# A change to a kernel

A Trainium2 kernel in raw Bass. Each change is traced through the code before it is run; then its result is given, and at the end why.

## The inputs

From the reference program:

~~~python
kernel_name = 'mk_conv_seq_d2_conv_nchw384_r4_aada41'
~~~

The reference program's inputs, by name, type and shape:

~~~text
x: float32 [32, 96, 32, 32]
L0_conv_key_v_input_reduction: float32 [32, 96, 32, 32]
L0_conv_wq: float32 [256, 96]
L0_conv_sq: float32 [256]
L0_conv_bq: float32 [256]
L0_conv_wkv: float32 [32, 96]
L0_conv_skv: float32 [32]
L0_conv_bkv: float32 [32]
L0_conv_wp: float32 [96, 256]
L0_conv_sp: float32 [96]
L0_conv_bp: float32 [96]
L0_conv_w1: float32 [384, 96]
L0_conv_s1: float32 [384]
L0_conv_b1: float32 [384]
L0_conv_wdw: float32 [384, 1, 3, 3]
L0_conv_bdw: float32 [384]
L0_conv_w2: float32 [96, 384]
L0_conv_s2: float32 [96]
L0_conv_b2: float32 [96]
L1_conv_g1: float32 [96]
L1_conv_b1: float32 [96]
L1_conv_Wc: float32 [96, 16, 3, 3]
L1_conv_g2: float32 [96]
L1_conv_b2: float32 [96]
L1_conv_w_fc1: float32 [96, 384]
L1_conv_b_fc1: float32 [384]
L1_conv_w_fc2: float32 [384, 96]
L1_conv_b_fc2: float32 [96]
~~~

## The kernel

This version passes the check below. Parts that the changes do not touch are left out, as marked.

~~~python
import numpy as np
from contextlib import ExitStack
import concourse.bass as bass
from concourse import mybir
F32, F16, BF16 = mybir.dt.float32, mybir.dt.float16, mybir.dt.bfloat16
ALU, ACT, AX = mybir.AluOpType, mybir.ActivationFunctionType, mybir.AxisListType
NIMG, CH, HW = 32, 96, 32
GROUPS, GC = 6, 16
PX, PY = 4, 2
AR, AC = HW // PY, HW // PX
BR, BC = AR + 1, AC + 1
CHUNK = 4
A_COLS, B_COLS = CHUNK * AR * AC, CHUNK * BR * BC
ITERS = 25
# ... lines 15 to 17 left out
NB_A, NB_B = AR * AC, BR * BC
RING = 3
OUTSIDE = 2.0 ** 36
def nnmf(nc, Wc, x_dram, h_dram):
    ctx = ExitStack()
    with ctx:
        sb = lambda n, s, d=F32: ctx.enter_context(nc.sbuf_tensor("nn_" + n, s, d))
        sem = lambda n: ctx.enter_context(nc.semaphore("nn_" + n))
        wsum = sb("wsum", [128, GROUPS]); wrec = sb("wrec", [128, GROUPS])
        w1 = sb("w1", [128, 2, 2, 2, GROUPS, 128], F16)
        w2 = sb("w2", [128, 2, 2, 2, GROUPS, 128], F16)
        ident = sb("ident", [128, 128], F16)
        blk = sb("blk", [128, 8, GC])
        hf = [sb(f"hf{u}", [128, GROUPS, A_COLS]) for u in (0, 1)]
        wz1 = sb("wz1", [128, 3, GROUPS, 128], F16)
        wz2 = sb("wz2", [128, 3, GROUPS, 128], F16)
        hh = [sb(f"hh{u}", [128, GROUPS, CHUNK, BR, AC], F16) for u in (0, 1)]
        z1 = [sb(f"z1{u}", [128, GROUPS, A_COLS], F16) for u in (0, 1)]
        z2 = [sb(f"z2{u}", [128, GROUPS, CHUNK, BR, AC], F16) for u in (0, 1)]
        zn = sb("zn", [128, 2, GROUPS, CHUNK, BR, BC], F16)
        zn1, zn2 = zn[:, 0], zn[:, 1]
        hl = [sb(f"hl{u}", [128, GROUPS, A_COLS], F16) for u in (0, 1)]
        xs = [sb(f"xs{u}", [128, GROUPS, CHUNK, NB_B]) for u in (0, 1)]
        nh_flat = sb("nh", [128, GROUPS * B_COLS], F16)
        nl_flat = sb("nl", [128, GROUPS * B_COLS], F16)
        nh, nl = (t[:, :].rearrange("p (g i r c) -> p g i r c", g=GROUPS, i=CHUNK, r=BR) for t in (nh_flat, nl_flat))
        taps = lambda t: t.rearrange("p (g c s x) -> p g c s x", g=GROUPS, c=GC, s=4)
        n_taps = GROUPS * GC * 4 * 3
        wraw = taps(nl_flat[:, 0:2 * n_taps].bitcast(F32))
        whi, wlo = taps(nh_flat[:, 0:n_taps]), taps(nh_flat[:, n_taps:2 * n_taps])
        yy = [sb(f"yy{i}", [128, B_COLS]) for i in range(RING)]
        low_c = sb("low_c", [128, 2])
        acc = [sb(f"acc{u}", [128, A_COLS]) for u in (0, 1)]
        sc, sy, sr = (sb(n, [128, A_COLS]) for n in ("sc", "sy", "sr"))
        P1 = [ctx.enter_context(nc.psum_tensor(f"nn_P1{i}", [128, 2, 512], F32)) for i in range(2)]
# ... lines 53 to 76 stand in the diff
            return bank.bitcast(F16)[:, 0:512]
        hi16 = np.float16(H_SCALE / CH)
        hi, lo = (float(np.array([v, v], np.float16).view(np.float32)[0]) for v in (hi16, H_SCALE / CH - float(hi16)))
        start_hh = lambda e, c: e.memset(hh[c][:, :, :, 0:AR].bitcast(F32), hi)
        start_hl = lambda e, c: e.memset(hl[c][:, :, :].bitcast(F32), lo)
        def start_z1(e, c):
            e.memset(z1[c][0:64, :, :].bitcast(F32), hi)
            return e.memset(z1[c][64:128, :, :].bitcast(F32), lo)
        def start_z2(e, c):
            e.memset(z2[c][0:64, :, :, 1:BR].bitcast(F32), hi)
            return e.memset(z2[c][64:128, :, :, 0:AR].bitcast(F32), hi)
# ... lines 88 to 98 stand in the diff
            sp.wait_ge(zeroed, 1)
            for g in range(GROUPS):
                sp.dma_start(wraw[0:16, g, :, 0:3, :], Wc[16 * g:16 * g + 16]).then_inc(w_loaded, 16)
            sp.wait_ge(w_loaded, 16 * GROUPS)
            rows = lambda p, y: wraw[p:p + 16, :, :, y:y + 3, :].rearrange("p g c s x -> p (g c) (s x)")
            for x in range(PX):
# ... lines 105 to 166 stand in the diff
                pair(sp, j, True)
# ... lines 168 to 175 stand in the diff
            pool.wait_ge(mask_step, 1)
            pool.affine_select(out=ident[:, :], in_=ident[:, :], compare_op=ALU.not_equal, fill=1.0, base=0,
                               pattern=[[-1, 128]], channel_multiplier=1).then_inc(id_done, 1)
            pool.memset(blk[:, :, :], 1.0 / H_SCALE).then_inc(mask_step, 1)
            pool.wait_ge(mask_step, 2)
            pool.affine_select(out=blk[:, :, :], in_=blk[:, :, :], compare_op=ALU.is_ge, fill=0.0, base=0,
# ... lines 182 to 218 stand in the diff
                e.wait_ge(zeroed, 4)
                for c in (0, 1):
                    start_hh(e, c)
                    start_hl(e, c).then_inc(h_init_pool, 1)
                for c in (0, 1):
                    start = e.memset(hf[c][:, :, :], H_SCALE / CH)
                start.then_inc(h_init_pool, 1)
            schedule(pool, first, slot, last)
        @block.scalar
        def _(act):
            act.preload_act_table_set("natural_log_exp_and_others")
            act.wait_ge(zeroed, 2)
            def logarithm(e, k, s, depth):
                n = 6 * s
                e.wait_ge(weighed, n + k + 1)
# ... lines 234 to 255 stand in the diff
            def log_sum(e, s):
                e.wait_ge(s_clamp, s)
                e.activation(sy[:, :], sc[:, :], ACT.Ln, bias=low_c[:, 1:2]).then_inc(s_log, 1)
# ... lines 259 to 285 stand in the diff
                exp_sum(e, s)
            schedule(act, lambda e, j: None, slot, last)
        @block.vector
        def _(dve):
            dve.memset(wraw[:, :, :, :, :], 0.0).then_inc(zeroed, 1)
            dve.memset(w1[:, :, :, :, :, :].bitcast(F32), 0.0)
            dve.memset(low_c[:, 0:1], -S_LOW)
            dve.memset(low_c[:, 1:2], S_LOW).then_inc(zeroed, 1)
            for u in (0, 1):
                dve.memset(hh[u][:, :, :, :, :].bitcast(F32), 0.0)
                dve.memset(z2[u][:, :, :, :, :].bitcast(F32), 0.0).then_inc(zeroed, 1)
            dve.wait_ge(w_loaded, 16 * (GROUPS + PX * PY - 1))
            wf = wraw[:, :, :, :, :].rearrange("p g c s x -> p g (c s x)")
            fl = wraw[:, :, :, :, :].rearrange("p g c s x -> p (g c s x)")
            dve.scalar_tensor_tensor(fl, fl, -1.0, fl, ALU.mult, ALU.max).then_inc(w_step, 1)
            dve.wait_ge(w_step, 1)
            dve.tensor_reduce(wsum[:, :], wf, AX.X, ALU.add).then_inc(w_step, 1)
            dve.wait_ge(w_step, 2)
            dve.tensor_scalar(wsum[:, :], wsum[:, :], EPS, 1.0 / W_SCALE, ALU.max, ALU.mult).then_inc(w_step, 1)
# ... lines 305 to 307 left out
            for g in range(GROUPS):
                dve.tensor_scalar(wf[:, g, :], wf[:, g, :], wrec[:, g:g + 1], None, ALU.mult).then_inc(w_step, 1)
            dve.wait_ge(w_step, 4 + GROUPS)
            fh, fo = (t[:, :, :, :, :].rearrange("p g c s x -> p (g c s x)") for t in (whi, wlo))
            dve.tensor_copy(fh, fl).then_inc(w_step, 1)
            dve.wait_ge(w_step, 5 + GROUPS)
            dve.tensor_tensor(fo, fl, fh, ALU.subtract).then_inc(w_step, 1)
            dve.wait_ge(w_step, 6 + GROUPS)
            for part, src in enumerate((whi, wlo)):
                for b in (0, 1):
                    for xa in range(PX):
                        for xb in range(PX):
                            kx = 2 + xb - 4 * b - xa
                            if 0 <= kx <= 2:
                                q = slice(32 * xa, 32 * xa + 32)
                                for a in (0, 1):
                                    s0 = 2 - 2 * a
                                    dve.tensor_copy(
                                        w1[q, part, a, b, :, :].rearrange("p g (x y c) -> p g x y c", x=4, y=2)[:, :, xb],
                                        src[q, :, :, s0:s0 + 2, kx].rearrange("p g c s -> p g s c")).then_inc(w_placed, 1)
            for q in range(12):
                dve.wait_ge(w_turned, q + 1)
# ... lines 330 to 335 stand in the diff
                    dve.tensor_copy(z[far, a, :, :], w[near, 0, a, 1, :, :]).then_inc(w_packed, 1)
                dve.tensor_copy(z[0:64, 2, :, :], w[near, 1, 0, 1, :, :]).then_inc(w_packed, 1)
                dve.tensor_copy(z[64:128, 2, :, :], w[near, 1, 1, 1, :, :]).then_inc(w_packed, 1)
            def update(e, c, g, d):
                e.wait_ge(ratio, 6 * d + g + 1)
                e.tensor_tensor(hf[c][:, g, :], P2[g % 3][:, :], hf[c][:, g, :], ALU.mult).then_inc(h_raw, 1)
            def last_add(e, c, s):
# ... lines 343 to 413 stand in the diff
            pe.wait_ge(w_placed, 48)
            pe.wait_ge(id_done, 1)
            w1f = w1[:, :, :, :, :, :].rearrange("p h a b g m -> p (h a b g) m")
            for q in range(12):
                if q >= 4:
                    pe.wait_ge(w_copied, q - 3)
                for r in range(4):
# ... lines 421 to 428 stand in the diff
                for a in (0, 1):
                    for wp, dp in PASSES:
                        for h in (0, 1):
                            src = hl[u][:, k, 256 * h:256 * h + 256] if dp else hh[u][:, k, 2 * h:2 * h + 2, 0:AR]
# ... lines 433 to 505 stand in the diff
HEADS, KD = 8, 32
MQ, HID = HEADS * KD, 4 * CH
PIX = HW * HW
HALF = PIX // 2
TAPS = 9
def attention_block(nc, x_in, wq, sq, bq, wkv, skv, bkv, wp, sp_, bp, w1, s1, b1, wdw, bdw, w2, s2, b2, g1, be1, x2_dram, xn_dram):
    ctx = ExitStack()
    with ctx:
        sb = lambda n, s, d=F32: ctx.enter_context(nc.sbuf_tensor("at_" + n, s, d))
# ... lines 515 to 610 left out
        sl = sb("sl", [128, HALF]); sy = [sb(f"sy{i}", [128, HALF]) for i in (0, 1)]; st = sb("st", [128, HALF]); sr = sb("sr", [128, HALF])
# ... lines 612 to 620 left out
        nd = sb("nd", [CH, HALF]); nl = sb("nl", [CH, HALF]); ny = sb("ny", [CH, HALF]); nt = sb("nt", [CH, HALF]); nr = sb("nr", [CH, HALF])
        xb = [sb(f"xb{p}", [CH, PX, PY, BR, BC]) for p in (0, 1)]
        PC = [ctx.enter_context(nc.psum_tensor(f"at_PC{i}", [128, 512], F32)) for i in (0, 1)]
        PL = [ctx.enter_context(nc.psum_tensor(f"at_PL{i}", [128, 512], F32)) for i in (0, 1)]
        PA = ctx.enter_context(nc.psum_tensor("at_PA", [128, 2, 512], F32))
        PB = ctx.enter_context(nc.psum_tensor("at_PB", [128, 2, 512], F32))
# ... lines 627 to 654 left out
        def _(e):
            flat = lambda ap: ap.rearrange("(a n) -> a n", n=1)
            n = 0
            for dst, src in (
                [(wq_r[:, m, 0:CH], wq[128 * m:128 * m + 128, :]) for m in (0, 1)] + [(wq_r[:, m, CH:], flat(bq[128 * m:128 * m + 128])) for m in (0, 1)]
                + [(sq_c[:, m:m + 1], flat(sq[128 * m:128 * m + 128])) for m in (0, 1)]
                + [(wkv_r[:, 0:CH], wkv), (wkv_r[:, CH:], flat(bkv)), (skv_c[:, :], flat(skv))]
                + [(w1_r[:, m, 0:CH], w1[128 * m:128 * m + 128, :]) for m in range(3)] + [(w1_r[:, m, CH:], flat(b1[128 * m:128 * m + 128])) for m in range(3)]
                + [(s1_c[:, m:m + 1], flat(s1[128 * m:128 * m + 128])) for m in range(3)] + [(bdw_c[:, m:m + 1], flat(bdw[128 * m:128 * m + 128])) for m in range(3)]
# ... lines 664 to 693 left out
        def _(e):
# ... lines 695 to 699 left out
            for t, v, r in ((ident, 1.0, 128), (minus_i, -1.0, 128), (centre, 1.0 - 1.0 / CH, CH)):
                e.affine_select(out=t[:, :], in_=t[:, :], compare_op=ALU.not_equal, fill=v, base=0, pattern=[[-1, r]], channel_multiplier=1).then_inc(s_pc, 1)
            e.affine_select(out=ones_k[:, :, :], in_=ones_k[:, :, :], compare_op=ALU.is_ge, fill=0.0, base=0, pattern=[[-KD, 4], [0, KD]], channel_multiplier=1).then_inc(s_pc, 1)
            e.wait_ge(s_pc, 4)
            e.affine_select(out=ones_k[:, :, :], in_=ones_k[:, :, :], compare_op=ALU.is_ge, fill=0.0, base=KD - 1, pattern=[[KD, 4], [0, KD]], channel_multiplier=-1).then_inc(s_pc, 1)
            e.wait_ge(s_start, 1)
            def step(e, i, p, t, conv, att, before):
                o = 1 - p; a = i + 1; ta = t + p
                first = isinstance(i, int) and i < 0
                def hidden_low(h, m):
# ... lines 710 to 713 left out
                    e.tensor_tensor(hd16[1][:, u, :], hd32[u % 2][:, :], hd16[0][:, u, :], ALU.subtract).then_inc(s_hd_lo, 1)
                def e_low(v):
# ... lines 716 to 718 left out
                    e.tensor_tensor(e16[1][:, v, :], e32[v % 2][:, :], e16[0][:, v, :], ALU.subtract).then_inc(s_e_lo, 1)
                def a_low(v):
# ... lines 721 to 723 left out
                    e.tensor_tensor(a16[1][:, v, :], a32[v % 2][:, :], a16[0][:, v, :], ALU.subtract).then_inc(s_a_lo, 1)
                if att:
# ... lines 726 to 728 left out
                    e.tensor_tensor(x16[1][:, :], x32[o][:, :], x16[0][:, :], ALU.subtract).then_inc(s_x_lo, 1)
# ... lines 730 to 739 left out
                if att:
                    for h in (0, 1):
# ... lines 742 to 745 left out
                        e.tensor_tensor(inner(xp[o][1]), x1[o][:, HALF * h:HALF * h + HALF].rearrange("p (r c) -> p r c", c=HW),
                                        inner(xp[o][0]), ALU.subtract).then_inc(s_x1_lo, 1)
            images(e, step, lambda e: None)
        @block.scalar
        def _(e):
            e.preload_act_table_set("natural_log_exp_and_others")
            e.wait_ge(s_start, 1)
            def step(e, i, p, t, conv, att, before):
                o = 1 - p; a = i + 1; ta = t + p
                first = isinstance(i, int) and i < 0
# ... lines 756 to 761 left out
                def norm(H, n, h=None):
# ... lines 763 to 765 left out
                    if n == 1:
# ... lines 767 to 769 left out
                        e.activation(vy[:, :], vl[:, :], ACT.Exp, scale=-0.5).then_inc(s_vy, 1)
                    if n == 2:
                        e.wait_ge(s_xm, H + 1)
                        e.activation(nl[:, :], xm[h][:, :], ACT.Ln).then_inc(s_nl, 1)
                        e.wait_ge(s_nl, H + 1)
                        e.activation(ny[:, :], nl[:, :], ACT.Exp, scale=-1.0).then_inc(s_ny, 1)
                def q_exp(v):
# ... lines 777 to 779 left out
                    e.activation(e32[v % 2][:, :], PB[:, v % 2, :], ACT.Exp).then_inc(s_e32, 1)
# ... lines 781 to 854 left out
        def _(e):
# ... lines 856 to 926 left out
            def step(e, i, p, t, conv, att, before):
                o = 1 - p; a = i + 1; ta = t + p
                first = isinstance(i, int) and i < 0
# ... lines 930 to 1019 left out
        def _(e):
# ... lines 1021 to 1027 left out
            def mlp_out(H, h):
                e.wait_ge(s_hd_lo, 3 * H + 3)
                e.wait_ge(s_va, H)
                for m in range(3):
                    for wp_, dp in PASSES:
                        mm = e.matmul(PL[0][0:CH, :], w2T[wp_][:, m, :], hd16[dp][:, 3 * h + m, :], start=(m, wp_, dp) == (0, 0, 0), stop=(m, wp_, dp) == (2, 0, 1))
# ... lines 1034 to 1044 left out
            def step(e, i, p, t, conv, att, before):
                o = 1 - p; a = i + 1
                first = isinstance(i, int) and i < 0
                def convolve(h, m):
# ... lines 1049 to 1053 left out
                    for tap in range(TAPS):
                        dy, dx = divmod(tap, 3)
                        for wp_, dp in PASSES:
                            mm = e.matmul(PC[u % 2][:, :], w1T[wp_][:, m, tap, :], xp[p][dp][:, 16 * h + dy:16 * h + dy + 16, dx:dx + HW],
                                          start=(tap, wp_, dp) == (0, 0, 0), stop=(tap, wp_, dp) == (TAPS - 1, 0, 1))
                    mm.then_inc(s_conv, 1)
                def q_rows(r):
# ... lines 1061 to 1065 left out
                    for n in range(4):
                        mm = e.matmul(PBf[:, 256 * n:256 * n + 256], x16[0][:, 128 * (4 * r + n):128 * (4 * r + n) + 128], wqT[0][:, :], start=n % 2 == 0, stop=n % 2 == 1, skip_group_check=True)
                    mm.then_inc(s_qt, 1)
                def q_cols(v):
# ... lines 1070 to 1074 left out
                    for n in range(4):
                        mm = e.matmul(PB[:, v % 2, 128 * n:128 * n + 128], qe[:, 4 * h + n, 4 * m:4 * m + 4, :].rearrange("p a b -> p (a b)"),
                                      minus_i[:, :], start=False, stop=n == 3)
                    mm.then_inc(s_q, 1)
                def mix(v):
# ... lines 1080 to 1082 left out
                    for dp in (0, 1):
                        mm = e.matmul(PA[:, 0, :], ones_k[:, :, :].rearrange("p a b -> p (a b)"), e16[dp][:, v, :], start=dp == 0, stop=dp == 1)
                    mm.then_inc(s_ss, 1)
                    if v > 0: e.wait_ge(s_a32, 4 * a + v)
                    for wp_, dp in PASSES:
                        mm = e.matmul(PA[:, 1, :], bd[wp_][:, :], e16[dp][:, v, :], start=(wp_, dp) == (0, 0), stop=(wp_, dp) == (0, 1))
# ... lines 1089 to 1091 left out
                if att:
                    e.wait_ge(s_x_lo, a + 1)
                    if not first: e.wait_ge(s_a32, 4 * a)
                    for h in (0, 1):
                        for wp_, dp in PASSES:
                            mm = e.matmul(PA[0:KD, h, :], wkvT[wp_][:, :], x16[dp][:, HALF * h:HALF * h + HALF], start=(wp_, dp) == (0, 0), stop=(wp_, dp) == (0, 1))
# ... lines 1098 to 1101 left out
                if att:
                    e.wait_ge(s_kexp, a + 1); e.wait_ge(s_kcopy, a + 1)
                    q_cols(0)
                    for n in range(8):
                        mm = e.transpose(PA[:, 0, 64 * n:64 * n + 64], kk[:, 128 * n:128 * n + 128], ident[0:64, 0:64])
# ... lines 1107 to 1110 left out
                if att:
                    e.wait_ge(s_kt, a + 1)
                    for n in range(8):
                        mm = e.matmul(PA[0:KD, 1, 0:KD], kt[:, n, 0:KD], kt[:, n, KD:2 * KD], start=n == 0, stop=n == 7)
# ... lines 1115 to 1122 left out
                if att:
                    e.wait_ge(s_a_lo, 4 * a + 4)
                    for h in (0, 1):
                        for m in (0, 1):
                            for wp_, dp in PASSES:
                                mm = e.matmul(PB[0:CH, h, :], wpT[wp_][:, m, :], a16[dp][:, 2 * h + m, :], start=(m, wp_, dp) == (0, 0, 0), stop=(m, wp_, dp) == (1, 0, 1))
# ... lines 1129 to 1135 left out
def token_mlp(nc, x2_dram, h_dram, g2, be2, wf1, bf1, wf2, bf2, out):
    ctx = ExitStack()
    with ctx:
# ... lines 1139 to 1185 left out
        PG = [ctx.enter_context(nc.psum_tensor(f"ml_PG{i}", [128, 512], F32)) for i in range(3)]
        PO = ctx.enter_context(nc.psum_tensor("ml_PO", [128, 512], F32))
        block = ctx.enter_context(nc.Block())
        B = NIMG // 2
        flat = lambda ap: ap.rearrange("(a n) -> a n", n=1)
# ... lines 1191 to 1416 left out
~~~

## The check

Each version is built for the chip and then run in the instruction-level simulator with its race detector on. The run must end, and the outputs must be finite and agree with the reference within bounds. A version can fail by a data race, a semaphore race, a deadlock, NaN or inf, wrong values, a read of memory that it has not written, or a refusal by the build. The simulator fills memory that was never written with NaN and refuses most reads of bytes that still belong to an earlier tile. The race detector takes semaphore waits and drains, with what follows from them, as order. Queue order serves between TensorE's matmuls and transposes, except in the row-tile case below; on another engine it does not order a compute instruction's write after an earlier compute instruction's read, whatever the distance. It also counts as data races, when nothing orders them, two engines on one PSUM bank and 32-partition quadrant, reads included; two matmuls from different row tiles of one tiling mode into one bank and quadrant; and two Pool instructions in which different Q7 cores both read or both write the same 16 partitions, the cores being counted from each operand's start partition. A wait on an engine's compute instruction covers its earlier compute instructions. Most reads of SBUF or PSUM bytes last written under another tensor's name are refused, padding included.

## Change 1, to the kernel above

~~~diff
--- before.py
+++ after.py
@@ -53,24 +53,25 @@
         P2 = [ctx.enter_context(nc.psum_tensor(f"nn_P2{i}", [128, 512], F32)) for i in range(3)]
         PS = ctx.enter_context(nc.psum_tensor("nn_PS", [128, 512], F32))
         w_loaded, zeroed, w_step = map(sem, ("w_loaded", "zeroed", "w_step"))
-        w_placed, w_turned, w_copied, mask_step, id_done, blk_done = map(sem, ("w_placed", "w_turned", "w_copied", "mask_step", "id_done", "blk_done"))
+        w_placed, w_turned, w_copied, mask_step, id_done = map(sem, ("w_placed", "w_turned", "w_copied", "mask_step", "id_done"))
         w_packed = sem("w_packed")
         x_loaded = [sem(f"x_loaded{u}") for u in (0, 1)]
         h_stored = [sem(f"h_stored{u}") for u in (0, 1)]
-        h_packed = [[sem(f"h_packed{u}{q}") for q in range(3)] for u in (0, 1)]
-        nu_packed = [sem(f"nu_packed{q}") for q in range(3)]
-        recon, weighed, logged, inverted, nu_back, nu_lo = map(sem, ("recon", "weighed", "logged", "inverted", "nu_back", "nu_lo"))
-        nu_hi = [sem(f"nu_hi{q}") for q in range(3)]
+        h_packed = [[sem(f"h_packed{u}{q}") for q in range(4)] for u in (0, 1)]
+        nu_packed = [sem(f"nu_packed{k}") for k in range(3)]
+        recon, weighed, logged, inverted, nu_back, nu_lo, nu_hi = map(sem, ("recon", "weighed", "logged", "inverted", "nu_back", "nu_lo", "nu_hi"))
         ratio, h_raw, summed, total, s_clamp, s_log, s_inv, s_back, s_refined = map(sem, ("ratio", "hraw", "summed", "total", "sclamp", "slog", "sinv", "s_back", "s_refined"))
-        h_near, h_far, h_hi, h_lo, h_init, h_init_pool, sum_done = map(sem, ("h_near", "h_far", "h_hi", "h_lo", "h_init", "h_init_pool", "sum_done"))
+        h_norm, h_init, h_init_pool, sum_done = map(sem, ("h_norm", "h_init", "h_init_pool", "sum_done"))
+        h_hi_first, h_hi, h_lo_first, h_lo = map(sem, ("h_hi_first", "h_hi", "h_lo_first", "h_lo"))
         block = ctx.enter_context(nc.Block())
         SLOTS = 2 * ITERS
         PAIRS = NIMG // (2 * CHUNK)
         Pv = [p[:, :, 0:B_COLS // 2] for p in P1]
         half = lambda t: t.rearrange("p (b n) -> p b n", b=2)
         flat_nu = lambda t, k: t[:, k].rearrange("p i r c -> p (i r c)")
-        inside = lambda c, q: hh[c][:, 2 * q:2 * q + 2, :, 0:AR].rearrange("p g i r c -> p (g i) (r c)")
-        blocks = lambda t, q: t[:, 2 * q:2 * q + 2, :].rearrange("p g (i n) -> p (g i) n", i=CHUNK)
+        UNIT = (slice(0, 1), slice(1, 2), slice(2, 4), slice(4, 6))
+        inside = lambda c, n: hh[c][:, UNIT[n], :, 0:AR].rearrange("p g i r c -> p (g i) (r c)")
+        blocks = lambda t, n: t[:, UNIT[n], :].rearrange("p g (i n) -> p (g i) n", i=CHUNK)
         S_LOW = EPS * X_SCALE / H_SCALE
         def PT(q):
             bank = (P1[0][:, 0, :], P1[0][:, 1, :], P1[1][:, 0, :], P1[1][:, 1, :])[q % 4]
@@ -88,11 +89,11 @@
         def schedule(e, first_fn, slot_fn, last_fn):
             with e.Fori(0, PAIRS) as j:
                 first_fn(e, j)
-                slot_fn(e, 0, SLOTS * j, 0, 0, j)
-                slot_fn(e, 1, SLOTS * j + 1, (SLOTS - 1) * j + 1, 1, j)
+                slot_fn(e, 0, SLOTS * j, 0, 0, j, 0)
+                slot_fn(e, 1, SLOTS * j + 1, (SLOTS - 1) * j + 1, 1, j, 0)
                 with e.Fori(1, ITERS) as i:
-                    slot_fn(e, 0, SLOTS * j + 2 * i, (SLOTS - 1) * j + 2 * i, 2, ITERS * j + i)
-                    slot_fn(e, 1, SLOTS * j + 2 * i + 1, (SLOTS - 1) * j + 2 * i + 1, 2, (ITERS - 1) * j + i)
+                    slot_fn(e, 0, SLOTS * j + 2 * i, (SLOTS - 1) * j + 2 * i, 2, ITERS * j + i, (ITERS - 1) * j + i)
+                    slot_fn(e, 1, SLOTS * j + 2 * i + 1, (SLOTS - 1) * j + 2 * i + 1, 2, (ITERS - 1) * j + i, (ITERS - 1) * j + i)
                 last_fn(e, SLOTS * j + SLOTS, (SLOTS - 1) * j + SLOTS, j)
         @block.sync
         def _(sp):
@@ -105,62 +106,82 @@
                 for y in range(PY):
                     if (x, y) != (0, 0):
                         sp.dma_start(rows(32 * x + 16 * y, y), rows(0, 0)).then_inc(w_loaded, 16)
-            flat = lambda t, q: t[:, 2 * q:2 * q + 2].rearrange("p g i r c -> p g (i r c)")
-            def pack_nu_hi(e, q, s):
-                e.wait_ge(nu_hi[q], 2 * s + 2)
-                e.dma_start(zn[64:128, :, 2 * q:2 * q + 2].rearrange("p z g i r c -> p z (g i r c)"),
-                            nh[64:128, 2 * q:2 * q + 2].rearrange("p g i r c -> p (g i r c)").unsqueeze(1).broadcast_to((64, 2, 2 * B_COLS))).then_inc(nu_packed[q], 16)
-                e.dma_start(flat(zn2, q)[0:64, :, 0:B_COLS - BC], flat(nh, q)[64:128, :, BC:B_COLS]).then_inc(nu_packed[q], 16)
-            def pack_nu_lo(e, q, s):
-                e.wait_ge(nu_lo, 6 * s + 2 * q + 2)
-                e.dma_start(flat(zn1, q)[0:64], flat(nl, q)[64:128]).then_inc(nu_packed[q], 16)
-            def pack_h_hi(e, c, q, splits):
-                k = 2 * q
-                e.wait_ge(h_hi, 3 * splits + q + 1)
-                e.dma_start(z1[c][0:64, k:k + 2].rearrange("p g (i n) -> p (g i) n", i=CHUNK), inside(c, q)[0:64]).then_inc(h_packed[c][q], 16)
-                e.dma_start(flat(z2[c], q)[0:64, :, AC:], flat(hh[c], q)[0:64, :, 0:CHUNK * BR * AC - AC]).then_inc(h_packed[c][q], 16)
-                e.dma_start(flat(z2[c], q)[64:128], flat(hh[c], q)[0:64]).then_inc(h_packed[c][q], 16)
-            def pack_h_lo(e, c, q, splits):
-                k = 2 * q
-                e.wait_ge(h_lo, 3 * splits + q + 1)
-                e.dma_start(z1[c][64:128, k:k + 2, :], hl[c][0:64, k:k + 2, :]).then_inc(h_packed[c][q], 16)
-            def slot(e, u, s, m, depth):
+            flat = lambda t, g: t[:, g].rearrange("p g i r c -> p g (i r c)")
+            def pack_nu_hi(e, k, s):
+                g = slice(k, k + 1)
+                e.wait_ge(nu_hi, 6 * s + k + 1)
+                e.dma_start(zn[64:128, :, g].rearrange("p z g i r c -> p z (g i r c)"),
+                            nh[64:128, g].rearrange("p g i r c -> p (g i r c)").unsqueeze(1).broadcast_to((64, 2, B_COLS))).then_inc(nu_packed[k % 3], 16)
+                e.dma_start(flat(zn2, g)[0:64, :, 0:B_COLS - BC], flat(nh, g)[64:128, :, BC:B_COLS]).then_inc(nu_packed[k % 3], 16)
+            def pack_nu_lo(e, k, s):
+                g = slice(k, k + 1)
+                e.wait_ge(nu_lo, 6 * s + k + 1)
+                e.dma_start(flat(zn1, g)[0:64], flat(nl, g)[64:128]).then_inc(nu_packed[k % 3], 16)
+            def pack_h_hi(e, c, n, done):
+                g = UNIT[n]
+                if n:
+                    e.wait_ge(h_hi, done + n)
+                else:
+                    e.wait_ge(h_hi_first, done + 1)
+                e.dma_start(z1[c][0:64, g].rearrange("p g (i n) -> p (g i) n", i=CHUNK), inside(c, n)[0:64]).then_inc(h_packed[c][n], 16)
+                e.dma_start(flat(z2[c], g)[0:64, :, AC:], flat(hh[c], g)[0:64, :, 0:CHUNK * BR * AC - AC]).then_inc(h_packed[c][n], 16)
+                e.dma_start(flat(z2[c], g)[64:128], flat(hh[c], g)[0:64]).then_inc(h_packed[c][n], 16)
+            def pack_h_lo(e, c, n, done):
+                g = UNIT[n]
+                if n:
+                    e.wait_ge(h_lo, done + n)
+                else:
+                    e.wait_ge(h_lo_first, done + 1)
+                e.dma_start(z1[c][64:128, g, :], hl[c][0:64, g, :]).then_inc(h_packed[c][n], 16)
+            def slot(e, u, s, m, depth, packed, rounds):
                 o = 1 - u
-                for q in (0, 1):
-                    pack_nu_hi(e, q, s)
-                    pack_nu_lo(e, q, s)
+                rest = 3 * (2 * rounds - 2 + u) if depth == 2 else None
+                if depth == 2:
+                    pack_h_hi(e, u, 1, rest)
+                    pack_h_lo(e, u, 1, rest)
+                pack_nu_hi(e, 0, s)
+                pack_nu_lo(e, 0, s)
+                if depth == 2:
+                    pack_h_hi(e, u, 2, rest)
+                pack_nu_hi(e, 1, s)
+                if depth == 2:
+                    pack_h_lo(e, u, 2, rest)
+                pack_nu_lo(e, 1, s)
+                pack_nu_hi(e, 2, s)
+                if depth == 2:
+                    pack_h_hi(e, u, 3, rest)
+                pack_nu_lo(e, 2, s)
+                pack_nu_hi(e, 3, s)
+                if depth == 2:
+                    pack_h_lo(e, u, 3, rest)
+                pack_nu_lo(e, 3, s)
+                pack_nu_hi(e, 4, s)
                 if depth:
                     pack_h_hi(e, o, 0, m - 1)
+                pack_nu_lo(e, 4, s)
+                if depth:
                     pack_h_lo(e, o, 0, m - 1)
-                    pack_h_hi(e, o, 1, m - 1)
-                pack_nu_hi(e, 2, s)
-                if depth:
-                    pack_h_lo(e, o, 1, m - 1)
-                pack_nu_lo(e, 2, s)
-                if depth:
-                    pack_h_hi(e, o, 2, m - 1)
-                    pack_h_lo(e, o, 2, m - 1)
+                pack_nu_hi(e, 5, s)
+                pack_nu_lo(e, 5, s)
             def load_x(e, u, j):
                 for g in range(GROUPS):
                     e.dma_start(xs[u][:, g, :, :], x_dram[bass.ds(8 * j + 4 * u, 4), g].rearrange("i p n -> p i n")).then_inc(x_loaded[u], 16)
-            def store_h(e, u, j, groups):
-                for g in groups:
+            def store_h(e, u, j):
+                for g in range(GROUPS):
                     e.dma_start(h_dram[bass.ds(8 * j + 4 * u, 4), g].rearrange("i p n -> p i n"), hf[u][:, g, :].rearrange("p (i n) -> p i n", i=4)).then_inc(h_stored[u], 16)
             def pair(e, j, more):
-                slot(e, 0, SLOTS * j, 0, 0)
-                slot(e, 1, SLOTS * j + 1, (SLOTS - 1) * j + 1, 1)
+                slot(e, 0, SLOTS * j, 0, 0, j, 0)
+                slot(e, 1, SLOTS * j + 1, (SLOTS - 1) * j + 1, 1, j, 0)
                 with e.Fori(1, ITERS) as i:
-                    slot(e, 0, SLOTS * j + 2 * i, (SLOTS - 1) * j + 2 * i, 2)
-                    slot(e, 1, SLOTS * j + 2 * i + 1, (SLOTS - 1) * j + 2 * i + 1, 2)
+                    slot(e, 0, SLOTS * j + 2 * i, (SLOTS - 1) * j + 2 * i, 2, ITERS * j + i, (ITERS - 1) * j + i)
+                    slot(e, 1, SLOTS * j + 2 * i + 1, (SLOTS - 1) * j + 2 * i + 1, 2, (ITERS - 1) * j + i, (ITERS - 1) * j + i)
                 if more:
                     for u in (0, 1):
                         e.wait_ge(weighed, 6 * SLOTS * j + 6 * SLOTS - 6 * (1 - u))
                         load_x(e, u, j + 1)
                 for u in (0, 1):
-                    e.wait_ge(h_near, SLOTS * j + SLOTS - (1 - u))
-                    store_h(e, u, j, (0, 1))
-                    e.wait_ge(h_far, 2 * SLOTS * j + 2 * SLOTS - 2 * (1 - u))
-                    store_h(e, u, j, (2, 3, 4, 5))
+                    e.wait_ge(h_norm, 4 * SLOTS * j + 4 * SLOTS - 4 * (1 - u))
+                    store_h(e, u, j)
             for u in (0, 1):
                 load_x(sp, u, 0)
             with sp.Fori(0, PAIRS - 1) as j:
@@ -168,8 +189,7 @@
             pair(sp, PAIRS - 1, False)
             for u in (0, 1):
                 sp.wait_ge(h_stored[u], 16 * GROUPS * PAIRS)
-            for q in range(3):
-                sp.wait_ge(h_packed[0][q], 64 * ITERS * PAIRS)
+            sp.wait_ge(h_packed[0][0], 64 * ITERS * PAIRS)
         @block.gpsimd
         def _(pool):
             pool.memset(ident[:, :], 0.0).then_inc(mask_step, 1)
@@ -182,37 +202,50 @@
                                pattern=[[-GC, 8], [0, GC]], channel_multiplier=1).then_inc(mask_step, 1)
             pool.wait_ge(mask_step, 3)
             pool.affine_select(out=blk[:, :, :], in_=blk[:, :, :], compare_op=ALU.is_ge, fill=0.0, base=GC - 1,
-                               pattern=[[GC, 8], [0, GC]], channel_multiplier=-1).then_inc(blk_done, 1)
+                               pattern=[[GC, 8], [0, GC]], channel_multiplier=-1).then_inc(mask_step, 1)
             def add(e, c, g, d):
                 e.wait_ge(h_raw, 6 * d + g + 1)
                 if g > 1:
                     e.wait_ge(summed, 4 * d + g - 1)
                 e.tensor_tensor(acc[c][:, :], (acc[c][:, :] if g > 1 else hf[c][:, 0, :]), hf[c][:, g, :], ALU.add).then_inc(summed, 1)
-            def normalise(e, c, q, s):
-                e.wait_ge(s_refined, s)
-                e.tensor_tensor(hf[c][:, 2 * q:2 * q + 2, :], hf[c][:, 2 * q:2 * q + 2, :], sr[:, :].unsqueeze(1).broadcast_to((128, 2, A_COLS)), ALU.mult).then_inc(h_far, 1)
-            def low(e, c, q, splits):
-                e.wait_ge(h_hi, 3 * splits + q + 1)
-                e.tensor_tensor(hl[c][:, 2 * q:2 * q + 2, :].rearrange("p g (i n) -> p (g i) n", i=CHUNK), blocks(hf[c], q), inside(c, q), ALU.subtract).then_inc(h_lo, 1)
-            def slot(e, u, s, m, depth, packed):
+            def normalise(e, c, n, s):
+                if n == 0:
+                    e.wait_ge(s_refined, s)
+                g = UNIT[n]
+                e.tensor_tensor(hf[c][:, g, :], hf[c][:, g, :], sr[:, :].unsqueeze(1).broadcast_to((128, g.stop - g.start, A_COLS)), ALU.mult).then_inc(h_norm, 1)
+            def low(e, c, n, done):
+                if n:
+                    e.wait_ge(h_hi, done + n)
+                else:
+                    e.wait_ge(h_hi_first, done + 1)
+                e.tensor_tensor(hl[c][:, UNIT[n], :].rearrange("p g (i n) -> p (g i) n", i=CHUNK), blocks(hf[c], n), inside(c, n), ALU.subtract).then_inc(h_lo if n else h_lo_first, 1)
+            def slot(e, u, s, m, depth, packed, rounds):
                 o = 1 - u
+                rest = 3 * (2 * rounds - 2 + u) if depth == 2 else None
+                if depth == 2:
+                    normalise(e, u, 1, s)
+                    low(e, u, 1, rest)
+                    normalise(e, u, 2, s)
+                    low(e, u, 2, rest)
                 if depth:
+                    add(e, o, 3, s - 1)
                     add(e, o, 4, s - 1)
-                    normalise(e, o, 1, s)
-                    low(e, o, 0, m - 1)
-                    normalise(e, o, 2, s)
+                if depth == 2:
+                    normalise(e, u, 3, s)
+                    low(e, u, 3, rest)
                 add(e, u, 1, s)
                 if depth:
-                    low(e, o, 1, m - 1)
-                    low(e, o, 2, m - 1)
+                    normalise(e, o, 0, s)
+                    low(e, o, 0, m - 1)
                 add(e, u, 2, s)
-                add(e, u, 3, s)
             def last(e, s, m, j):
+                for n in (1, 2, 3):
+                    normalise(e, 0, n, s)
+                add(e, 1, 3, s - 1)
                 add(e, 1, 4, s - 1)
-                normalise(e, 1, 1, s)
-                normalise(e, 1, 2, s)
-                for q in range(3):
-                    e.wait_ge(h_packed[0][q], 64 * ITERS * j + 64 * ITERS)
+                for n in range(4):
+                    normalise(e, 1, n, s)
+                e.wait_ge(h_packed[0][0], 64 * ITERS * j + 64 * ITERS)
                 for u in (0, 1):
                     e.wait_ge(h_stored[u], 96 * j + 96)
             def first(e, j):
@@ -234,22 +267,18 @@
                 if depth or k >= RING:
                     e.wait_ge(nu_lo, n + k - RING + 1)
                 e.activation(half(yy[k % RING][:, :]), Pv[k % 2], ACT.Ln).then_inc(logged, 1)
-            def exponential(e, k, s):
+            def nu_high(e, k, s):
                 e.wait_ge(logged, 6 * s + k + 1)
+                e.activation(flat_nu(nh, k), yy[k % RING][:, :], ACT.Exp, scale=-1.0).then_inc(nu_hi, 1)
+            def nu_full(e, k, s):
                 e.activation(yy[k % RING][:, :], yy[k % RING][:, :], ACT.Exp, scale=-1.0).then_inc(inverted, 1)
-            def nu_high(e, k, s):
-                e.wait_ge(inverted, 6 * s + k + 1)
-                e.activation(flat_nu(nh, k), yy[k % RING][:, :], ACT.Copy).then_inc(nu_hi[k // 2], 1)
             def invert(e, k, s, depth):
                 logarithm(e, k, s, depth)
-                exponential(e, k, s)
                 nu_high(e, k, s)
-            def split(e, c, q, s):
-                if q:
-                    e.wait_ge(h_far, 2 * s - 2 + q)
-                else:
-                    e.wait_ge(h_near, s)
-                e.activation(inside(c, q), blocks(hf[c], q), ACT.Copy).then_inc(h_hi, 1)
+                nu_full(e, k, s)
+            def split(e, c, n, s):
+                e.wait_ge(h_norm, 4 * s - 4 + n + 1)
+                e.activation(inside(c, n), blocks(hf[c], n), ACT.Copy).then_inc(h_hi if n else h_hi_first, 1)
             def clamp_sum(e, s):
                 e.wait_ge(total, s)
                 e.activation(sc[:, :], PS[:, :], ACT.Relu, bias=low_c[:, 0:1]).then_inc(s_clamp, 1)
@@ -259,27 +288,30 @@
             def exp_sum(e, s):
                 e.wait_ge(s_log, s)
                 e.activation(sy[:, :], sy[:, :], ACT.Exp, scale=-1.0).then_inc(s_inv, 1)
-            def slot(e, u, s, m, depth, packed):
+            def slot(e, u, s, m, depth, packed, rounds):
                 o = 1 - u
+                if depth == 2:
+                    split(e, u, 1, s - 1)
                 invert(e, 0, s, depth)
+                if depth == 2:
+                    split(e, u, 2, s - 1)
                 invert(e, 1, s, depth)
+                invert(e, 2, s, depth)
+                if depth == 2:
+                    split(e, u, 3, s - 1)
                 if depth:
                     clamp_sum(e, s)
-                logarithm(e, 2, s, depth)
+                logarithm(e, 3, s, depth)
                 if depth:
                     log_sum(e, s)
-                exponential(e, 2, s)
+                nu_high(e, 3, s)
                 if depth:
                     exp_sum(e, s)
-                nu_high(e, 2, s)
-                invert(e, 3, s, depth)
+                nu_full(e, 3, s)
+                invert(e, 4, s, depth)
                 if depth:
                     split(e, o, 0, s)
-                    split(e, o, 1, s)
-                invert(e, 4, s, depth)
                 invert(e, 5, s, depth)
-                if depth:
-                    split(e, o, 2, s)
             def last(e, s, m, j):
                 clamp_sum(e, s)
                 log_sum(e, s)
@@ -330,6 +362,8 @@
                 dve.tensor_copy(w2[:, :, :, :, :, :].rearrange("p h a b g m -> p (h a b g m)")[:, 512 * q:512 * q + 512],
                                 PT(q)).then_inc(w_copied, 1)
             dve.wait_ge(w_copied, 12)
+            for p in P1:
+                dve.memset(p[:, :, :], 0.0).then_inc(w_packed, 1)
             for z, w, near, far in ((wz1, w1, slice(0, 64), slice(64, 128)), (wz2, w2, slice(64, 128), slice(0, 64))):
                 for a in (0, 1):
                     dve.tensor_copy(z[near, a, :, :], w[near, 0, a, 1, :, :]).then_inc(w_packed, 1)
@@ -343,71 +377,71 @@
                 e.wait_ge(summed, 4 * s)
                 e.wait_ge(h_raw, 6 * s)
                 e.tensor_tensor(acc[c][:, :], acc[c][:, :], hf[c][:, 5, :], ALU.add).then_inc(sum_done, 1)
-            def refine_sum(e, s):
+            def refine_sum(e, s, depth):
                 e.wait_ge(s_inv, s)
+                if depth == 2:
+                    e.wait_ge(h_norm, 4 * s - 4)
                 e.scalar_tensor_tensor(sc[:, :], PS[:, :], S_LOW, sy[:, :], ALU.max, ALU.mult).then_inc(s_back, 1)
                 e.wait_ge(s_back, s)
                 e.scalar_tensor_tensor(sr[:, :], sc[:, :], 2.0, sy[:, :], ALU.subtract, ALU.mult, reverse0=True).then_inc(s_refined, 1)
-            def normalise(e, c, s):
-                e.wait_ge(s_refined, s)
-                e.tensor_tensor(hf[c][:, 0:2, :], hf[c][:, 0:2, :], sr[:, :].unsqueeze(1).broadcast_to((128, 2, A_COLS)), ALU.mult).then_inc(h_near, 1)
             def weigh(e, u, k, s):
                 e.wait_ge(recon, 6 * s + k + 1)
                 e.scalar_tensor_tensor(Pv[k % 2], Pv[k % 2], EPS * H_SCALE * W_SCALE, half(xs[u][:, k, :, :].rearrange("p i n -> p (i n)")),
                                        ALU.max, ALU.mult).then_inc(weighed, 1)
             def residual(e, k, s):
-                e.wait_ge(nu_hi[k // 2], 2 * s + k % 2 + 1)
+                e.wait_ge(nu_hi, 6 * s + k + 1)
                 e.tensor_tensor(Pv[k % 2], Pv[k % 2], half(flat_nu(nh, k)), ALU.mult).then_inc(nu_back, 1)
             def nu_low(e, k, s):
                 e.wait_ge(nu_back, 6 * s + k + 1)
+                e.wait_ge(inverted, 6 * s + k + 1)
                 e.scalar_tensor_tensor(half(flat_nu(nl, k)), Pv[k % 2], 1.0, half(yy[k % RING][:, :]),
                                        ALU.subtract, ALU.mult, reverse0=True).then_inc(nu_lo, 1)
             def finish_nu(e, k, s):
                 residual(e, k, s)
                 nu_low(e, k, s)
-            def slot(e, u, s, m, depth, packed):
+            def slot(e, u, s, m, depth, packed, rounds):
                 o = 1 - u
                 if depth < 2:
                     e.wait_ge(x_loaded[u], 96 * packed + 96)
                 weigh(e, u, 0, s)
+                if depth:
+                    update(e, o, 3, s - 1)
                 finish_nu(e, 0, s)
                 weigh(e, u, 1, s)
                 if depth:
                     update(e, o, 4, s - 1)
+                finish_nu(e, 1, s)
+                weigh(e, u, 2, s)
+                if depth:
                     update(e, o, 5, s - 1)
                     last_add(e, o, s)
-                finish_nu(e, 1, s)
-                weigh(e, u, 2, s)
-                weigh(e, u, 3, s)
-                if depth:
-                    refine_sum(e, s)
-                finish_nu(e, 2, s)
-                if depth:
-                    normalise(e, o, s)
                 else:
                     e.wait_ge(h_init_pool, 3 * packed + 3)
+                finish_nu(e, 2, s)
+                weigh(e, u, 3, s)
                 update(e, u, 0, s)
                 finish_nu(e, 3, s)
+                if depth:
+                    refine_sum(e, s, depth)
+                weigh(e, u, 4, s)
                 update(e, u, 1, s)
-                weigh(e, u, 4, s)
+                finish_nu(e, 4, s)
                 weigh(e, u, 5, s)
-                finish_nu(e, 4, s)
+                update(e, u, 2, s)
                 finish_nu(e, 5, s)
-                update(e, u, 2, s)
-                update(e, u, 3, s)
             def first(e, j):
                 e.wait_ge(zeroed, 4)
                 for c in (0, 1):
                     start_z1(e, c)
                     start_z2(e, c).then_inc(h_init, 1)
             def last(e, s, m, j):
+                update(e, 1, 3, s - 1)
                 update(e, 1, 4, s - 1)
                 update(e, 1, 5, s - 1)
                 last_add(e, 1, s)
-                refine_sum(e, s)
-                normalise(e, 1, s)
-                for q in range(3):
-                    e.wait_ge(h_packed[0][q], 64 * ITERS * j + 64 * ITERS)
+                refine_sum(e, s, 2)
+                e.wait_ge(h_norm, 4 * s)
+                e.wait_ge(h_packed[0][0], 64 * ITERS * j + 64 * ITERS)
             schedule(dve, first, slot, last)
         @block.tensor
         def _(pe):
@@ -421,8 +455,8 @@
                     mm = pe.transpose(PT(q)[:, 128 * r:128 * r + 128], w1f[:, 4 * q + r, :], ident[:, :])
                 mm.then_inc(w_turned, 1)
             pe.wait_ge(w_copied, 12)
-            pe.wait_ge(blk_done, 1)
-            pe.wait_ge(w_packed, 12)
+            pe.wait_ge(mask_step, 4)
+            pe.wait_ge(w_packed, 14)
             PASSES = ((0, 0), (1, 0), (0, 1))
             def reconstruct(u, k):
                 out = [P1[k % 2][:, h, 0:B_COLS // 2].rearrange("p (i r c) -> p i r c", i=2, r=BR) for h in (0, 1)]
@@ -433,73 +467,83 @@
                             pe.matmul(out[h][:, :, 1 - a:1 - a + AR, 1:BC], w1[:, wp, a, 0, k, :], src,
                                       start=(a, wp, dp) == (0, 0, 0), stop=False, skip_group_check=True)
                 return out
-            def reconstruct_near(u, k, out):
-                for a in (0, 1):
-                    for h in (0, 1):
-                        pe.matmul(out[h][:, :, 1 - a:1 - a + AR, 0:AC], wz1[:, a, k, :], z1[u][:, k, 256 * h:256 * h + 256],
-                                  start=False, stop=False, skip_group_check=True)
-                for h in (0, 1):
-                    mm = pe.matmul(out[h][:, :, :, 0:AC], wz1[:, 2, k, :], z2[u][:, k, 2 * h:2 * h + 2], start=False, stop=True, skip_group_check=True)
-                mm.then_inc(recon, 1)
             def correlate(k):
                 for a in (0, 1):
                     for wp, dp in PASSES:
                         pe.matmul(P2[k % 3][:, :], w2[:, wp, a, 0, k, :], (nh, nl)[dp][:, k, :, 1 - a:1 - a + AR, 1:BC],
-                                  start=(a, wp, dp) == (0, 0, 0), stop=False)
-            def correlate_near(k):
-                for a in (0, 1):
-                    pe.matmul(P2[k % 3][:, :], wz2[:, a, k, :], zn1[:, k, :, 1 - a:1 - a + AR, 0:AC], start=False, stop=False)
-                pe.matmul(P2[k % 3][:, :], wz2[:, 2, k, :], zn2[:, k, :, 0:AR, 0:AC], start=False, stop=True).then_inc(ratio, 1)
+                                  start=(a, wp, dp) == (0, 0, 0), stop=False, skip_group_check=True)
+            def recon_near(u, k, out, a, h):
+                return pe.matmul(out[h][64:128, :, 1 - a:1 - a + AR, 0:AC], wz1[:, a, k, 64:128], z1[u][:, k, 256 * h:256 * h + 256],
+                                 start=False, stop=False, skip_group_check=True)
+            def recon_low(u, k, out, h):
+                return pe.matmul(out[h][64:128, :, :, 0:AC], wz1[:, 2, k, 64:128], z2[u][:, k, 2 * h:2 * h + 2], start=False, stop=True, skip_group_check=True)
+            def corr_near(g, a):
+                return pe.matmul(P2[g % 3][0:64, :], wz2[:, a, g, 0:64], zn1[:, g, :, 1 - a:1 - a + AR, 0:AC], start=False, stop=False, skip_group_check=True)
+            def corr_low(g):
+                return pe.matmul(P2[g % 3][0:64, :], wz2[:, 2, g, 0:64], zn2[:, g, :, 0:AR, 0:AC], start=False, stop=True, skip_group_check=True)
             def sum_up(e, c, s):
                 e.wait_ge(sum_done, s)
                 e.matmul(PS[:, :], blk[:, :, :].rearrange("p x c -> p (x c)"), acc[c][:, :], start=True, stop=True).then_inc(total, 1)
-            def recon_group(e, u, k, s, m, depth, packed):
+            def recon_far(e, u, k, s, m, depth, rounds):
                 if depth or k >= 2:
                     e.wait_ge(nu_lo, 6 * s + k - 1)
                 if depth == 2:
-                    e.wait_ge(h_lo, 3 * m - 6 + k // 2 + 1)
-                out = reconstruct(u, k)
+                    if k:
+                        e.wait_ge(h_lo, 3 * (2 * rounds - 2 + u) + (0, 1, 2, 2, 3, 3)[k])
+                    else:
+                        e.wait_ge(h_lo_first, m - 1)
+                return reconstruct(u, k)
+            def near(e, u, k, g, s, depth, packed, rounds, out):
                 if depth == 2:
-                    e.wait_ge(h_packed[u][k // 2], 64 * packed)
-                reconstruct_near(u, k, out)
+                    n = (0, 1, 2, 2, 3, 3)[k]
+                    e.wait_ge(h_packed[u][n], 64 * (rounds if n else packed))
+                if g is None:
+                    for a in (0, 1):
+                        for h in (0, 1):
+                            recon_near(u, k, out, a, h)
+                    recon_low(u, k, out, 0)
+                    recon_low(u, k, out, 1).then_inc(recon, 1)
+                else:
+                    e.wait_ge(nu_packed[g % 3], 96 * (s if k >= 3 else s - 1) + (48 if g < 3 else 96))
+                    recon_near(u, k, out, 0, 0)
+                    corr_near(g, 0)
+                    recon_near(u, k, out, 0, 1)
+                    recon_near(u, k, out, 1, 0)
+                    corr_near(g, 1)
+                    recon_near(u, k, out, 1, 1)
+                    recon_low(u, k, out, 0)
+                    corr_low(g).then_inc(ratio, 1)
+                    recon_low(u, k, out, 1).then_inc(recon, 1)
             def correlate_group(e, g, s, first=False):
                 e.wait_ge(nu_lo, 6 * s + g + 1)
                 if not first or g >= 3:
                     e.wait_ge(h_raw, 6 * s + g - 2)
                 correlate(g)
             def close_group(e, g, s):
-                e.wait_ge(nu_packed[g // 2], 48 * s + 48)
-                correlate_near(g)
-            def slot(e, u, s, m, depth, packed):
+                e.wait_ge(nu_packed[g % 3], 96 * s + (48 if g < 3 else 96))
+                corr_near(g, 0)
+                corr_near(g, 1)
+                corr_low(g).then_inc(ratio, 1)
+            def slot(e, u, s, m, depth, packed, rounds):
                 if depth == 1:
                     e.wait_ge(h_init, 2 * packed + 2)
-                recon_group(e, u, 0, s, m, depth, packed)
-                if depth:
-                    correlate_group(e, 4, s - 1)
-                recon_group(e, u, 1, s, m, depth, packed)
-                if depth:
-                    close_group(e, 4, s - 1)
-                    correlate_group(e, 5, s - 1)
-                    close_group(e, 5, s - 1)
-                recon_group(e, u, 2, s, m, depth, packed)
-                if depth:
-                    sum_up(e, 1 - u, s)
-                recon_group(e, u, 3, s, m, depth, packed)
-                for g in (0, 1):
-                    correlate_group(e, g, s, first=not depth)
-                    close_group(e, g, s)
-                recon_group(e, u, 4, s, m, depth, packed)
-                recon_group(e, u, 5, s, m, depth, packed)
-                for g in (2, 3):
-                    correlate_group(e, g, s, first=not depth)
-                    close_group(e, g, s)
+                for k in range(GROUPS):
+                    out = recon_far(e, u, k, s, m, depth, rounds)
+                    if k == 3 and depth:
+                        sum_up(e, 1 - u, s)
+                    near(e, u, k, (k + 3) % GROUPS if depth or k >= 3 else None, s, depth, packed, rounds, out)
+                    if k >= 2:
+                        correlate_group(e, k - 2, s, first=not depth)
+                    elif depth:
+                        correlate_group(e, k + 4, s - 1)
             def first(e, j):
                 e.wait_ge(h_init, 2 * j + 1)
                 e.wait_ge(h_init_pool, 3 * j + 2)
             def last(e, s, m, j):
+                close_group(e, 3, s - 1)
                 correlate_group(e, 4, s - 1)
+                close_group(e, 4, s - 1)
                 correlate_group(e, 5, s - 1)
-                close_group(e, 4, s - 1)
                 close_group(e, 5, s - 1)
                 sum_up(e, 1, s)
             schedule(pe, first, slot, last)
~~~

### Trace

1. Hunks in order.
 - Semaphores: `blk_done` goes; `h_packed` has four per chunk; `nu_packed` is indexed by k%3; `nu_hi` becomes one semaphore; `h_norm` replaces `h_near`/`h_far`; `h_hi_first` and `h_lo_first` are new. `UNIT` is groups 0, 1, 2:4, 4:6.
 - `schedule`: a `rounds` argument.
 - Sync: per-group nu packs (`zn`), per-unit h packs (`z1`, `z2`), new order, stores on `h_norm`.
 - Pool: `mask_step` reaches 4; Pool does all normalising of `hf`; `low` per unit; adds reordered.
 - ScalarE: `nu_high` takes Exp of `yy` straight into `nh`, then `nu_full` turns `yy` into its exponential in place; splits per unit.
 - VectorE: memset of both `P1` tensors (`w_packed` 14); update 3 moved to the next slot; `refine_sum` waits `h_norm`; `nu_low` waits `inverted`.
 - TensorE: near matmuls with M=64 into `P1` partitions 64:128 and `P2` partitions 0:64, interleaved.

2. `mask_step`: memset `ident` 1, memset `blk` 2, first `blk` select 3, second 4. TensorE's `wait_ge(mask_step, 4)` is met only by the last. `w_packed`: 2 memsets plus 2*(2*2+2)=12 copies, 14. The memsets follow `dve.wait_ge(w_copied, 12)`, so the transposes and their copies are over.

3. Do narrow near matmuls lose a product? A tap with b=1 needs kx = xb-xa-2 >= 0, so xb is 2 or 3, which is M 64:128, and xa is 0 or 1. Output 64:128 suffices for `P1`; the transposed `w2` needs only 0:64. The start matmul clears the bits of all four quadrants in its bank. Near matmuls overwrite column 0 in quadrants 2 and 3 and add elsewhere. Column 0 of `P1` partitions 0:64 now gets no matmul; its first value is the memset's 0, and `weigh` and `residual` rewrite it. The packs read only `nh[64:128]` and `nl[64:128]`, and far correlation reads columns 1:BC, so the value reaches no product. All operands have K=128, one row tile.

4. `P2` banks. Slot s: k=2 correlates 0; k=3 closes 0, correlates 1; k=4 closes 1, correlates 2; k=5 closes 2, correlates 3. In slot s+1, k=0 closes 3, correlates 4; k=1 closes 4, correlates 5; k=2 closes 5. Each bank has one open group. Correlate 0 waits `h_raw` 6s-2, which is update 3 of round s-1; correlate 3 waits 6s+1, update 0. `last` closes 3, 4, 5, leaving `ratio` at 6*50=300 for pair 0.

5. `nu_packed[g % 3]`: 48 per group, 96 per slot. Could group 3's DMAs fill the wait of group 0, 96s+48? They need `nu_hi` 6s+4, hence `weighed` for k=3, hence `recon` for k=3, which `near` increments after that wait. Group 3's wait, 96(s-1)+96, in slot s at k=0 likewise precedes `recon` 0 and so the next pack. The same holds for the other two semaphores.

6. `h_packed`: 3 hi + 1 lo DMAs, 64. Unit 0 of chunk 0 is packed in slot 1 and in every u=1 trip: 25 per pair; at j=0, i=1 one is due, `packed`=1. Unit 0 of chunk 1: 24 per pair, i at trip i. Units 1 to 3: 24 per pair, `rounds`=24j+i. At j=1, i=1: 26 for chunk 0 unit 0, 25 for the rest; the counts agree. The final 64*ITERS*PAIRS agrees for `[0][0]`.

7. `h_hi`/`h_lo`: `rest` = 3(2*rounds-2+u). At j=0, i=1, u=0 it is 0; u=1, 3; j=1, i=1, u=0: 3*48=144, after 48 depth-2 slots. Match. First-unit counts: 49 per pair, `m-1` before the slot. At s=2, m-1=1, so one is done and the second is awaited.

8. `h_norm`: round r gives 4r-3 to 4r. Slot s does unit 0 of round s, slot s+1 units 1 to 3. `split(e, u, 1, s-1)` waits 4s-6, unit 1 of round s-1. `refine_sum` waits 4s-4 before overwriting `sr`, so all of round s-1 has read it. In `last`, Pool does units 1 to 3 of chunk 0 (199-3=196) before needing anything of round 50, so VectorE's wait of 196 does not deadlock; chunk 1 then brings 200. Stores wait 196 and 200.

9. Pool's `normalise` writes `hf[c]` after its own adds read it: `s_refined` s follows `total`, `sum_done` and `summed` 4s, the completion of add 4. `low` rewrites `hl` of chunk c only after `s_refined`, behind `sum_up` at k=3, later than TensorE's use of the previous round. Both close.

10. ScalarE, `yy`. The lines are
 `e.wait_ge(logged, 6 * s + k + 1)`
 `e.activation(flat_nu(nh, k), yy[k % RING][:, :], ACT.Exp, scale=-1.0).then_inc(nu_hi, 1)`
 `e.activation(yy[k % RING][:, :], yy[k % RING][:, :], ACT.Exp, scale=-1.0).then_inc(inverted, 1)`.
 At s=0, k=0: Ln writes `yy[0]`, `logged`=1, the wait passes. `nu_high` reads all of `yy[0]`, and `nu_full` writes all of `yy[0]`. What orders that write after that read?

11. `nu_full` has no wait. The wait on `logged` stands before `nu_high` and covers only Ln. `nu_hi` 6s+k+1 would mark the end of the read, but ScalarE never waits on it. For k=3, `exp_sum` sits between and waits `s_log`, whose increment comes from `log_sum`, issued before `nu_high`; it does not cover the read either. The Trainium skill on PSUM describes the ScalarE queue as strict FIFO, but the check states that outside TensorE queue order does not order a write after an earlier read, whatever the distance. Before the change `yy` was exponentiated first and `nu_high` read it after a wait on `inverted`; the next write of that buffer came behind a `nu_lo` wait. The reversed order creates a write after a read with no semaphore, at every k of every slot, beginning with s=0, k=0.

12. The other side of `yy`: `nu_low` waits `inverted`, and `logarithm` for k+3 waits `nu_lo` of k. In `nh`, the next write of group k follows `recon` k of the next slot, behind its correlation and its packing wait. Both are ordered.

13. Ranking: the counts, bank order and narrow matmuls hold. The unordered pair on `yy` is met in the first slot on every schedule, before any output. The forecast is a data race on `yy[0]` between `nu_high`'s read and `nu_full`'s write.

Verdict before the run: it fails with a data race (chance of passing: 6 in 100).

### Result

The version passed the check.

## Why change 1 passed

A near version failed with a data race:

~~~text
RaceCondition: Single-core race (core 0)
READ(nn_hh1) without proper synchronization with prior op WRITE(nn_hh1) which is Activation instruction #1406, but this READ is only synchronized with Activation instructions through #1405.
Prior Instruction I-5972 : ACT Activation wait:S[nn_h_norm]>=R[Activation_tmp_5969] out=[dt.float16@nn_hh1_set:[[3264, 128], [136, 4], [1, 128]]] in=[dt.float32@nn_hf1_set:[[3072, 128], [1, 512]], 0, 1, 0] func=ActivationFunctionType.Copy  update:S[nn_h_hi_first]++1
[cut]
~~~

From that version to this one (the hunks that bear on the fault; 6 others are left out):

~~~diff
--- before.py
+++ after.py
@@ -485,5 +485,5 @@
                 e.wait_ge(sum_done, s)
                 e.matmul(PS[:, :], blk[:, :, :].rearrange("p x c -> p (x c)"), acc[c][:, :], start=True, stop=True).then_inc(total, 1)
-            def recon_far(e, u, k, s, depth, packed, rounds):
+            def recon_far(e, u, k, s, m, depth, rounds):
                 if depth or k >= 2:
                     e.wait_ge(nu_lo, 6 * s + k - 1)
@@ -492,5 +492,5 @@
                         e.wait_ge(h_lo, 3 * (2 * rounds - 2 + u) + (0, 1, 2, 2, 3, 3)[k])
                     else:
-                        e.wait_ge(h_lo_first, packed)
+                        e.wait_ge(h_lo_first, m - 1)
                 return reconstruct(u, k)
             def near(e, u, k, g, s, depth, packed, rounds, out):
@@ -529,5 +529,5 @@
                     e.wait_ge(h_init, 2 * packed + 2)
                 for k in range(GROUPS):
-                    out = recon_far(e, u, k, s, depth, packed, rounds)
+                    out = recon_far(e, u, k, s, m, depth, rounds)
                     if k == 3 and depth:
                         sum_up(e, 1 - u, s)
~~~

The easiest place to break is TensorE's read of `hh` and `hl` group 0. `h_lo_first` is one semaphore for both chunks, raised once in each slot of depth 1 or 2, so 49 times per pair. The increment of the slot with number m is for chunk `o`, which the next slot reads. That slot's `e.wait_ge(h_lo_first, m - 1)`, with its own m, names exactly it. `low` itself waits on `h_hi_first`, so the wait covers the split into `hh` too.

The near version waited `packed`, a count of one chunk's rounds. At j=0, i=1, u=0 both values are 1. At u=1, `packed` is 1 but m is 3, so 2 is needed; chunk 0's increment already met the wait. `reconstruct` could then read `hh1` before `split(e, o, 0, s)` had written it. The message names that Activation Copy into `nn_hh1`, updating `h_hi_first`, and a read synchronized only through #1405. The reader is not named, but #1405 fits this matmul: at k=0 it also waits `nu_lo` 6s-1, which through `inverted` covers ScalarE up to `nu_full` of k=4, the instruction just before that split. The trip is not named; u=1, i=1 is the first at which the count falls short. The six other hunks are not printed.

The deciding rule comes from the code: a threshold on a shared semaphore must count every chunk's increments.

The trace in hindsight. Steps 11 and 13 went wrong; step 10 only asks the question. They took `nu_full`'s write of `yy` after `nu_high`'s read for a race that the detector would report. The pass shows that the detector accepts this pair. The check's wording about a write after an earlier read would suggest otherwise, and no printed line or message gives the reason. Here both instructions read the same elements of `yy` in the same order, and `nu_full` rewrites them in place; no chip run is shown. The steps gave no weight to that shape, and step 13 had the fault met on every schedule.

Step 7 checked sync's wait on the first-unit counts and never reached TensorE's `e.wait_ge(h_lo_first, m - 1)`, the wait that mattered. Working out m for u=1, i=1 gives 3, and slot 2 makes the second increment, so the wait is exact. The counts in steps 4, 5 and 6 stand on recount. So do the thresholds in step 8, but its "199-3=196" is a false derivation: `h_norm` is 193 when `last` begins, and three units bring it to 196.

To carry over. When a semaphore per chunk or unit is shared between two chunks, recompute every engine's wait as the total of both chunks' increments, and test it at the second chunk's first loop trip, where a per-chunk count first falls short.
